# A change to a kernel

A Trainium2 kernel in raw Bass. Each change is traced through the code before it is run; then its result is given, and at the end why.

## The inputs

From the reference program:

~~~python
kernel_name = 'mk_hybrid_d1_jaxref_r8_48b586'
~~~

The reference program's inputs, by name, type and shape:

~~~text
L0_attn_a_x: float32 [8, 256, 512]
L0_attn_a_Win: float32 [64, 512]
L0_attn_a_bin: float32 [64]
L0_attn_a_ln1_w: float32 [4, 64]
L0_attn_a_ln1_b: float32 [4, 64]
L0_attn_a_phz_re: float32 [4, 64]
L0_attn_a_phz_im: float32 [4, 64]
L0_attn_a_lc_re: float32 [4, 64]
L0_attn_a_lc_im: float32 [4, 64]
L0_attn_a_sc_lin: float32 [4, 64]
L0_attn_a_ln2_w: float32 [4, 64]
L0_attn_a_ln2_b: float32 [4, 64]
L0_attn_a_W1: float32 [4, 256, 64]
L0_attn_a_b1: float32 [4, 256]
L0_attn_a_W2: float32 [4, 64, 256]
L0_attn_a_b2: float32 [4, 64]
L0_attn_a_lnl_w: float32 [64]
L0_attn_a_lnl_b: float32 [64]
L0_attn_a_Wout: float32 [512, 64]
L0_attn_a_bout: float32 [512]
L0_attn_b_Wq: float32 [4096, 512]
L0_attn_b_Wk: float32 [1024, 512]
L0_attn_b_Wv: float32 [1024, 512]
L0_attn_b_Wo: float32 [512, 4096]
L0_attn_b_q_norm_w: float32 [128]
L0_attn_b_k_norm_w: float32 [128]
L0_ffn_gate_w: float32 [1792, 512]
L0_ffn_gate_su: float32 [1792, 4]
L0_ffn_gate_sv: float32 [4, 512]
L0_ffn_up_w: float32 [1792, 512]
L0_ffn_up_su: float32 [1792, 4]
L0_ffn_up_sv: float32 [4, 512]
L0_ffn_down_w: float32 [512, 1792]
L0_ffn_down_su: float32 [512, 4]
L0_ffn_down_sv: float32 [4, 1792]
~~~

## The kernel

This version passes the check below. Parts that the changes do not touch are left out, as marked.

~~~python
from contextlib import ExitStack
import math
import numpy as np
import concourse.bass as bass
from concourse import mybir
F32 = mybir.dt.float32
F32R = mybir.dt.float32r
ALU = mybir.AluOpType
ACT = mybir.ActivationFunctionType
AX = mybir.AxisListType
P = 128
BATCH, SEQ, DM = 8, 256, 512
TOK = BATCH * SEQ
NT = TOK // P
KC = DM // P
BLK = 512
TPB = BLK // P
NBLK = TOK // BLK
DEPTH, DIM, DFF = 4, 64, 256
FC = DFF // P
NG2 = P // DIM
INNER, RANK = 1792, 4
IC = INNER // P
HEADS, KVH, HD = 32, 8, 128
GRP = HEADS // KVH
STILES = SEQ // P
SC = P + SEQ
UNITS = KVH * BATCH
KVQ = 2 * HD + GRP * HD
LN_EPS, RMS_EPS = 1e-5, 1e-6
NEG_INF = -1e30
SLOPE0 = 2 ** (-2 ** (-(math.log2(HEADS) - 3)))
SLOPES = [float(np.float32(SLOPE0 * SLOPE0 ** i)) for i in range(HEADS)]
VEC = {}
# ... lines 35 to 38 left out
NVEC = sum(w for _, w in VEC.values())
PASSES = ((0, 0), (0, 1), (1, 0))
SB_BASE, SB_TOP = 16512, 229344
WSLOTS = 3
NORMS = 2 * DEPTH + 1
LEVELS = SEQ.bit_length() - 1
def counts(events):
    return {e: n + 1 for n, e in enumerate(events)}
class Steps:
    def __init__(self, pools):
        self.steps, self.pools = {}, pools
    def add(self, key, engine, us, after=(), urgent=5, takes=None, leaves=None):
        self.steps[key] = (engine, us, [a if isinstance(a[0], tuple) else (a, None) for a in after], urgent, takes, leaves)
# ... lines 52 to 63 left out
        self.place, self.before, holder = {}, {}, {}
# ... lines 65 to 103 left out
def hybrid_block(nc, x_in, win, vecs, b1, w1, w2, wout, bout, ffn_w, lr_long, lr_short, wqkv, wo, qk_w, out, weff_gu, weff_dn):
    with ExitStack() as ctx:
        cursor, placed = {"keep": SB_BASE}, {}
        def place(where, name, shape, dt=F32):
            at = cursor[where]
            cursor[where] = at + (math.prod(shape[1:]) * 4 + 31) // 32 * 32
            assert cursor[where] <= SB_TOP, (name, cursor[where])
            placed[name] = at
            return nc.alloc_sbuf_tensor_at(name, shape, dt, offset=at)
        def over(name, shape, dt, first):
            return nc.alloc_sbuf_tensor_at(name, shape, dt, offset=placed[first])
        def sem(name):
            return ctx.enter_context(nc.semaphore(name))
        pe, act, dve, pool, sp = nc.tensor, nc.scalar, nc.vector, nc.gpsimd, nc.sync
        psum = ctx.enter_context(nc.psum_tensor("psum", [P, 8, 512], F32))
# ... lines 119 to 151 left out
        scale_mm, aux_free, row_done, tile_mm, tile_hi = (sem(n) for n in (
            "scale_mm", "aux_free", "row_done", "tile_mm", "tile_hi"))
        gu_hi, gu_lo, dn_hi, dn_lo = (sem(n) for n in ("gu_hi", "gu_lo", "dn_hi", "dn_lo"))
        gate_mm, up_mm, dn_mm, dn_part = (sem(n) for n in ("gate_mm", "up_mm", "dn_mm", "dn_part"))
        gate_done, d_done, d_hi, d_lo, fx_done = (sem(n) for n in ("gate_done", "d_done", "d_hi", "d_lo", "fx_done"))
        a_row, a_tile, a_thi, a_tlo = (sem(n) for n in ("a_row", "a_tile", "a_thi", "a_tlo"))
        kv_mm, k_sq, k_rs0, k_rs, v_hi, v_lo, k_sc, kT_mm, kT_hi, kT_lo = (sem(n) for n in (
            "kv_mm", "k_sq", "k_rs0", "k_rs", "v_hi", "v_lo", "k_sc", "kT_mm", "kT_hi", "kT_lo"))
        q_mm, q_sq, q_ss, q_rs0, q_rs, q_sc, qT_mm, qT_hi, qT_lo = (sem(n) for n in (
            "q_mm", "q_sq", "q_ss", "q_rs0", "q_rs", "q_sc", "qT_mm", "qT_hi", "qT_lo"))
        sc_mm, biased_done, exp_done, rsum_done, prob_done = (sem(n) for n in (
            "sc_mm", "biased_done", "exp_done", "rsum_done", "prob_done"))
        pT_mm, pT_hi, pT_lo, at_mm, oT_hi, oT_lo, o_mm, o_add = (sem(n) for n in (
            "pT_mm", "pT_hi", "pT_lo", "at_mm", "oT_hi", "oT_lo", "o_mm", "o_add"))
        wkv_hi, wkv_lo, wo_hi, wo_lo = (sem(n) for n in ("wkv_hi", "wkv_lo", "wo_hi", "wo_lo"))
        wq_hi, wq_lo = [sem(f"wq_hi{h}") for h in range(2)], [sem(f"wq_lo{h}") for h in range(2)]
        rel_done, mask_done, alibi_done, kw_done = (sem(n) for n in ("rel_done", "mask_done", "alibi_done", "kw_done"))
        def sb1(name, shape, dt=F32):
            return place("phase1", name, shape, dt)
        win_c = sb1("win_c", [P, KC, DIM])
        vec = sb1("vec", [P, NVEC])
        vec_c = sb1("vec_c", [P, NVEC])
        b1_sb = sb1("b1_sb", [P, DEPTH, FC])
        w1_sb = sb1("w1_sb", [P, DEPTH, DFF])
        w2_c = sb1("w2_c", [P, DEPTH * FC, DIM])
# ... lines 177 to 186 left out
        NS = NBLK
        SETS = 2
        SW = BLK // NG2
        SJ = SW // P
# ... lines 191 to 195 left out
        def ffn_buffers(where, tag):
            head = "ffn2_head" if tag == "b" else where
            d = {}
            d["wgu"] = [place(where if s else head, f"wgu{s}{tag}", [P, 2, 2 * DM], F32R) for s in range(WSLOTS)]
            d["wdn"] = [place(where if s else head, f"wdn{s}{tag}", [P, 2, DM], F32R) for s in range(WSLOTS)]
            d["xn"] = place(where, f"xn{tag}", [P, 2, DM])
            d["xT"] = [[place(where, f"xT{s}{part}{tag}", [P, KC, BLK], F32R) for part in "hl"] for s in range(2)]
            d["gate"] = place(where, f"gate{tag}", [P, 2, BLK])
            d["d"] = place(where, f"d{tag}", [P, BLK])
            d["dT"] = [[place(where, f"dT{s}{part}{tag}", [P, BLK], F32R) for part in "hl"] for s in range(2)]
            return d
        F1 = ffn_buffers("phase1", "a")
        FB = [F1, None]
        LR_ROWS = 3 * RANK
# ... lines 210 to 215 left out
        STACK_XT = (0, 1, 1, 0)
# ... lines 217 to 220 left out
            def pe_step(key, us, after, takes=None, leaves=None):
                o.add(key, "pe", us * slow, after, urg, takes, leaves)
            def step(key, engine, us, after, leaves=None):
                o.add(key, engine, us, after, urg, None, leaves if leaves and not lead else None)
# ... lines 225 to 274 left out
        def set_up_steps(o):
# ... lines 276 to 297 left out
            for t in range(NT):
                T = t // TPB
# ... lines 300 to 304 left out
        def norm_steps(o, r, T, made):
            for t in range(T * TPB, (T + 1) * TPB):
                late = r == 2
                o.add(("ln", r, t), "dve", 0.86, [made[t % TPB]] + ([("ln", r, t - 1)] if ("ln", r, t - 1) in o.steps else []), 8 if late else 2)
            o.add(("inv", r, T), "pool", 1.3, [("ln", r, (T + 1) * TPB - 1)] + (
                [("inv", r, T - 1)] if ("inv", r, T - 1) in o.steps else []), 8 if late else 2)
        def block_steps(o, p, T):
            for j in range(TPB):
                last = [("frow", T, j - 1) if j else ("frow", T - 1, TPB - 1)] if T or j else []
                free = [("up", (T - 1) * IC - 1, 1)] if T >= 2 else []
                if p == 0 and T < 3:
                    free.append(("proj", (0, 2, 3)[T], 0))
                o.add(("frow", T, j), "dve", 0.55, ([("inv", 1, T)] if p == 0 else [("inv", 3, T)] if T else []) + last + free,
                      1, ("row", 1))
                o.add(("fxT", T, j), "pe", 0.45, [("frow", T, j)] + ([("fxT", *last[0][1:])] if last else []), 1, ("bank", 1),
                      ("frow", T, j))
                o.add(("fxhi", T, j), "act", 0.6, [("fxT", T, j)], 1)
                o.add(("fxlo", T, j), "dve", 0.69, [("fxhi", T, j)], 1, None, ("fxT", T, j))
# ... lines 323 to 395 left out
        PLAN = (first, second)
        GATE, UP, DOWN, AUX = 0, 1, 2, (6, 7)
        OWN, SUM, PREP = (2, 3), 4, 5
        STACK_PE = ("xT", "proj", "var", "rtr", "idc", "conv", "w1", "idw", "w2", "out")
        STACK_ACT = ("xc", "sq", "silu", "hid")
        STACK_DVE = ("row", "h", "eps", "yn", "ur", "zr", "zi", "pr", "xadd")
        STACK_POOL = ("rstd", "ui", "pi", "bout")
        def stack_counts(engine, names):
            return [counts(e for name, a, b in order1[engine] if name in names and a == s
                           for e in ([(name, b, 0), (name, b, 1)] if name in ("hid", "xadd") else [(name, b)]))
                    for s in range(NS)]
        ON_PE, ON_ACT = stack_counts("pe", STACK_PE), stack_counts("act", STACK_ACT)
        ON_DVE, ON_POOL = stack_counts("dve", STACK_DVE), stack_counts("pool", STACK_POOL)
        aux_freed = counts((p, *k) for p, o in enumerate((order1, order3)) for k in o["dve"] if k[0] in ("smul", "fxlo"))
        loads = [(0, n) for n in range(IC, NBLK * IC)] + [(1, n) for n in range(NBLK * IC)]
        def load_value(p, n):
            return 16 * ([e for e in loads if e[1] % WSLOTS == n % WSLOTS].index((p, n)) + 1)
        def chunk(p, n):
            return p * NBLK * IC + n
        def fresh(p, n):
            return p == 0 and n < IC
        def wait_bank(p, key):
            for name, a, b in PLAN[p].before.get(key, ()):
                if name in ("smul", "fxlo"):
                    pe.wait_ge(aux_free, aux_freed[p, name, a, b])
                elif name == "hid":
                    pe.wait_ge(stk_act[a], ON_ACT[a][name, b, FC - 1])
                elif name == "xc":
                    pe.wait_ge(stk_act[a], ON_ACT[a][name, b])
                elif name == "xadd":
                    pe.wait_ge(stk_dve[a], ON_DVE[a][name, b, NG2 - 1])
                else:
                    pe.wait_ge(stk_dve[a], ON_DVE[a][name, b])
        def wait_row(p, key):
            for name, a, j in PLAN[p].before[key]:
                if name == "fxT":
                    dve.wait_ge(tile_mm, 4 * (p * NBLK + a) + j + 1)
                else:
                    dve.wait_ge(stk_pe[a], ON_PE[a][name, j])
            return row_buffer(p, key)
        def row_buffer(p, key):
            return FB[p]["xn"][:, PLAN[p].place[key], :]
        def spare(p, key):
            return AUX[PLAN[p].place[key]]
        def col(name, layer=None):
            a, w = VEC[name]
            return vec[:, a:a + w] if layer is None else vec[:, a + layer:a + layer + 1]
        def col_c(name, layer=0):
            a, w = VEC[name]
            return vec_c[:, a + layer:a + layer + 1]
        cols = {n: i for i, n in enumerate(("m", "a", "b", "q", "z", "ri", "c1", "s1", "r", "rho", "t0", "t1", "t2",
                                            "za", "zb", "absi"))}
        def C(n):
            return sm[:, cols[n], :]
        def mm3(out_ap, pairs, start=True, stop=True):
            n, last = 0, len(pairs) * len(PASSES) - 1
            for stat, mov in pairs:
                for a, b in PASSES:
                    ins = pe.matmul(out_ap, stat[a], mov[b], start=start and n == 0, stop=stop and n == last)
                    n += 1
            return ins
        def stack_bank(s, name, n):
            if s > 0:
                return spare(0, (name, s, n))
            if name in ("conv", "w2"):
                return SUM
            return OWN[{"xT": n % 2, "proj": 0, "var": 1, "rtr": 0}[name]]
        def pair_bank(s, name, n):
            if s > 0:
                return AUX[0]
            return OWN[0] if name == "w1" or n == 0 else SUM
        xv = x_in.rearrange("(t p) d -> p t d", p=P)
        def fetch(n):
            if n >= 2:
                sp.wait_ge(gu_lo, n - 1)
                sp.wait_ge(dn_lo, n - 1)
            else:
                sp.wait_ge(lr_lo_done, 2)
            sp.dma_start(stage[:, n % 2, :], ffn_w[n]).then_inc(raw_in[n % 2], 16)
        def load_gu(p, n):
            T, i = divmod(n, IC)
            r = n % WSLOTS
            if p == 0 and T == 1:
                sp.wait_ge(gu_out[i % WSLOTS], 16 * (i // WSLOTS + 1))
            if p == 0 and n - WSLOTS < IC:
                sp.wait_ge(gu_out[r], 16 * ((n - WSLOTS) // WSLOTS + 1))
            if n >= WSLOTS:
                sp.wait_ge(up_mm, chunk(p, n - WSLOTS) + 1)
            elif n == 0:
                sp.wait_ge(wo_lo, 2 * KVH)
            sp.dma_start(FB[p]["wgu"][r][:].bitcast(F32), weff_gu[i]).then_inc(gu_in[r], 16)
        def load_dn(p, n):
            T, i = divmod(n, IC)
            r = n % WSLOTS
            if p == 0 and T == 1:
                sp.wait_ge(dn_out[i % WSLOTS], 16 * (i // WSLOTS + 1))
            if p == 0 and n - WSLOTS < IC:
                sp.wait_ge(dn_out[r], 16 * ((n - WSLOTS) // WSLOTS + 1))
            if n >= WSLOTS:
                sp.wait_ge(dn_mm, chunk(p, n - WSLOTS) + 1)
            elif n == 0:
                sp.wait_ge(wo_lo, 2 * KVH)
            sp.dma_start(FB[p]["wdn"][r][:].bitcast(F32), weff_dn[i]).then_inc(dn_in[r], 16)
# ... lines 499 to 531 left out
        def pool_ln_inverse(r, T):
            a, b = T * TPB, (T + 1) * TPB
            pool.wait_ge(ln_done[r], b)
            pool.tensor_scalar(ln_var[:, a:b], ln_mv[:, a:b, 1], LN_EPS, None, ALU.add).then_inc(inv_half, 1)
            inverses.append(r)
            pool.wait_ge(inv_half, len(inverses))
            pool.tensor_tensor(ln_rstd[:, a:b], ln_var[:, a:b], mneg_half[:, 0:b - a], ALU.pow).then_inc(inv_done[r], 1)
        inverses = []
        REST = slice(1, DEPTH)
        def pool_phase1():
# ... lines 542 to 559 left out
            def table(k):
# ... lines 561 to 575 left out
                pool.wait_ge(tab_pool, n_tab + 3)
                pool.tensor_tensor(c1, c1, ta, ALU.subtract).then_inc(tab_pool, 1)
                pool.wait_ge(tab_pool, n_tab + 4)
                pool.tensor_tensor(s1, s1, tb, ALU.add).then_inc(tab_pool, 1)
# ... lines 580 to 609 left out
        def act_ffn(p, what, a, b):
            F = FB[p]
            if what == "guhi":
                r = a % WSLOTS
                act.wait_ge(aux_free, aux_freed[0, "smul", a, 1])
                if a >= WSLOTS:
                    act.wait_ge(up_mm, a - WSLOTS + 1)
                    act.wait_ge(gu_out[r], 16 * (a // WSLOTS))
                act.activation(F["wgu"][r][:, 0, :], stage[:, a % 2, 0:2 * DM], ACT.Copy).then_inc(gu_hi, 1)
            elif what == "dnhi":
                r = a % WSLOTS
                act.wait_ge(aux_free, aux_freed[0, "smul", a, 2])
                if a >= WSLOTS:
                    act.wait_ge(dn_mm, a - WSLOTS + 1)
                    act.wait_ge(dn_out[r], 16 * (a // WSLOTS))
                act.activation(F["wdn"][r][:, 0, :], stage[:, a % 2, 2 * DM:], ACT.Copy).then_inc(dn_hi, 1)
            elif what == "gsilu":
                g = chunk(p, a)
# ... lines 628 to 633 left out
            elif what == "dhi":
                g = chunk(p, a)
                act.wait_ge(d_done, g + 1)
                if a >= 2:
                    act.wait_ge(dn_mm, g - 1)
                act.activation(F["dT"][a % 2][0][:], F["d"][:], ACT.Copy).then_inc(d_hi, 1)
            elif what == "fxhi":
                act.wait_ge(tile_mm, 4 * (p * NBLK + a) + b + 1)
# ... lines 642 to 649 left out
        def act_phase1():
# ... lines 651 to 660 left out
            for what, a, b in order1["act"]:
# ... lines 662 to 670 left out
                elif what == "xc":
# ... lines 672 to 676 left out
                    act.activation(stack_xT[STACK_XT[a]][:, :, b * P:(b + 1) * P],
                                   psum[:, stack_bank(a, "xT", b), :].rearrange("p (k c) -> p k c", k=KC),
                                   ACT.Copy).then_inc(stk_act[a], 1)
                elif what == "sq":
                    l, odd = divmod(b, 2)
# ... lines 682 to 730 left out
        def dve_rows(dst, r, t):
            dve.wait_ge(inv_done[r], t // TPB + 1)
            return dve.tensor_scalar(dst, x[:, t, :], ln_mv[:, t, 0:1], ln_rstd[:, t:t + 1], ALU.subtract, ALU.mult)
        def dve_ffn(p, what, a, b):
            F = FB[p]
# ... lines 736 to 739 left out
            elif what == "fxlo":
                dve.wait_ge(tile_hi, 4 * (p * NBLK + a) + b + 1)
                c_ = slice(b * P, (b + 1) * P)
                dve.tensor_tensor(F["xT"][a % 2][1][:, :, c_],
                                  psum[:, spare(p, ("fxT", a, b)), :].rearrange("p (k c) -> p k c", k=KC),
                                  F["xT"][a % 2][0][:, :, c_].bitcast(F32), ALU.subtract).then_inc(aux_free, 1)
            elif what == "smul":
                part = stage[:, a % 2, b * DM:(b + 1) * DM]
                dve.wait_ge(scale_mm, 3 * a + b + 1)
                dve.wait_ge(raw_in[a % 2], 16 * (a // 2 + 1))
                dve.tensor_tensor(part, part, psum[:, spare(p, ("scale", a, b)), :], ALU.mult).then_inc(aux_free, 1)
            elif what == "gulo":
                dve.wait_ge(gu_hi, a + 1)
                w = F["wgu"][a % WSLOTS]
                dve.tensor_tensor(w[:, 1, :], stage[:, a % 2, 0:2 * DM], w[:, 0, :].bitcast(F32),
                                  ALU.subtract).then_inc(gu_lo, 1)
            elif what == "dnlo":
                dve.wait_ge(dn_hi, a + 1)
                w = F["wdn"][a % WSLOTS]
                dve.tensor_tensor(w[:, 1, :], stage[:, a % 2, 2 * DM:], w[:, 0, :].bitcast(F32),
                                  ALU.subtract).then_inc(dn_lo, 1)
            elif what == "d":
                g = chunk(p, a)
# ... lines 763 to 767 left out
            elif what == "dlo":
                dve.wait_ge(d_hi, chunk(p, a) + 1)
                dT = F["dT"][a % 2]
                dve.tensor_tensor(dT[1][:], F["d"][:], dT[0][:].bitcast(F32), ALU.subtract).then_inc(d_lo, 1)
            elif what == "fx":
                t = a * TPB + b
# ... lines 774 to 779 left out
        FOLD = counts(k for k in order1["dve"] if k[0] == "fold")
        n_step = [0]
        def step(ins):
            ins.then_inc(prep_dve, 1)
            n_step[0] += 1
            dve.wait_ge(prep_dve, n_step[0])
# ... lines 786 to 801 left out
        def dve_root():
            dve.wait_ge(inv_abs, 1)
            dve.wait_ge(base_done, 1)
            step(dve.tensor_tensor(C("t0"), C("ri"), C("ri"), ALU.mult))
            step(dve.tensor_tensor(C("t0"), C("t0"), C("q"), ALU.mult))
            step(dve.tensor_scalar(C("t0"), C("t0"), -0.5, 1.5, ALU.mult, ALU.add))
            step(dve.tensor_tensor(C("ri"), C("ri"), C("t0"), ALU.mult))
            step(dve.tensor_tensor(C("c1"), C("a"), C("ri"), ALU.mult))
            step(dve.tensor_tensor(C("s1"), C("b"), C("ri"), ALU.mult))
            step(dve.tensor_tensor(C("r"), C("q"), C("ri"), ALU.mult))
            dve.tensor_tensor(C("r"), C("r"), C("m"), ALU.mult).then_inc(rho_in, 1)
# ... lines 813 to 828 left out
        def dve_table(k):
# ... lines 830 to 840 left out
            dve.wait_ge(tab0_dve, 4 * k + 1)
            dve.scalar_tensor_tensor(out=c1, in0=c0, scalar=cn, in1=ta, op0=ALU.mult, op1=ALU.subtract).then_inc(tab0_dve, 1)
            dve.wait_ge(tab0_dve, 4 * k + 2)
            dve.scalar_tensor_tensor(out=s1, in0=s0, scalar=cn, in1=tb, op0=ALU.mult, op1=ALU.add).then_inc(tab0_dve, 1)
        def dve_scan_start():
            dve.wait_ge(rho_in, 1)
            step(dve.tensor_tensor(C("t0"), C("c1"), col("lc_re"), ALU.mult))
            step(dve.tensor_tensor(C("t1"), C("s1"), col("lc_im"), ALU.mult))
            step(dve.tensor_tensor(C("za"), C("t0"), C("t1"), ALU.subtract))
            step(dve.tensor_tensor(C("t0"), C("c1"), col("lc_im"), ALU.mult))
            step(dve.tensor_tensor(C("t1"), C("s1"), col("lc_re"), ALU.mult))
            step(dve.tensor_tensor(C("zb"), C("t0"), C("t1"), ALU.add))
            dve.tensor_scalar(C("zb"), C("zb"), -1.0, None, ALU.mult).then_inc(scan0_done, 1)
        def dve_centred(w, n):
            step(dve.tensor_reduce(means[:, 0:n], w, AX.X, ALU.add))
            step(dve.tensor_scalar(means[:, 0:n], means[:, 0:n], 1.0 / DIM, None, ALU.mult))
            return dve.tensor_tensor(w, w, means[:, 0:n].rearrange("p (n o) -> p n o", o=1).broadcast_to([P, n, DIM]),
                                     ALU.subtract)
# ... lines 859 to 887 left out
        def dve_phase1():
            dve.memset(long_raw, 0.0).then_inc(zero_done, 1)
            step(dve.memset(sm[:], 0.0))
            for what, a, b in order1["dve"]:
# ... lines 892 to 908 left out
                elif what == "lr" and a == 2:
                    dve.wait_ge(lr_hi_done, 1)
                    dve.tensor_tensor(long_st[32:64, :], long_raw[32:64, :], long_st[32:64, :].bitcast(F32),
                                      ALU.subtract).then_inc(lr_lo_done, 1)
                elif what == "lr" and a == 3:
                    dve.wait_ge(lr_hi_done, 2)
                    dve.tensor_tensor(short_st[64:96, :, :], short_raw[64:96, :, :], short_st[64:96, :, :].bitcast(F32),
                                      ALU.subtract).then_inc(lr_lo_done, 1)
                elif what == "row":
                    dve_rows(wait_row(0, (what, a, b)), 0, a * TPB + b).then_inc(stk_dve[a], 1)
# ... lines 919 to 978 left out
        def pe_ffn(p, what, a, b):
            F = FB[p]
# ... lines 981 to 1043 left out
        def pe_phase1():
            pe.wait_ge(const_done, 10)
            for what, a, b in order1["pe"]:
# ... lines 1047 to 1049 left out
                if what == "vecc":
                    pe.wait_ge(vec_in, 16 * NG2)
                    pe.matmul(psum[:, PREP, 0:NVEC], center[:], vec[:], start=True, stop=True).then_inc(fold_mm, 1)
                elif what == "b1f":
                    pe.wait_ge(small_in, 16 * 3)
# ... lines 1055 to 1060 left out
                elif what == "boutf":
                    pe.wait_ge(wout_in, 16 * 3)
                    pe.wait_ge(fold_dve, FOLD["fold", 3, 0])
                    pe.matmul(psum[:, PREP, :], col("lnl_b")[0:DIM].broadcast_to([DIM, P]), wout_sb[0:DIM, :], start=True,
                              stop=True).then_inc(fold_mm, 1)
                elif what == "xT":
                    pe.wait_ge(stk_dve[a], ON_DVE[a]["row", b])
# ... lines 1068 to 1098 left out
                elif what == "idc":
                    pe.wait_ge(stk_dve[a], ON_DVE[a]["h", 2 * b])
                    pe.matmul(psum[:, SUM, 0:SW], ident[:], hres[q][:], start=True, stop=False).then_inc(stk_pe[a], 1)
                elif what == "conv":
                    pe.wait_ge(fold_dve, FOLD["fold", 1, 0])
# ... lines 1104 to 1107 left out
                    pe.matmul(psum[:, bank, 0:SW], center_s[:, b, :], buf_b[q][:], start=False,
                              stop=True).then_inc(stk_pe[a], 1)
                elif what == "w1":
                    pe.wait_ge(fold_dve, FOLD["fold", 2, 0])
# ... lines 1112 to 1119 left out
                elif what == "idw":
                    pe.wait_ge(stk_dve[a], ON_DVE[a]["h", 2 * b + 1])
                    pe.matmul(psum[:, SUM, 0:SW], ident[:], hres[q][:], start=True, stop=False).then_inc(stk_pe[a], 1)
                elif what == "w2":
                    pe.wait_ge(fold_dve, FOLD["fold", 4, 0])
# ... lines 1125 to 1143 left out
        def phase1_over(engine):
            engine.wait_ge(dn_mm, NBLK * IC)
            engine.wait_ge(d_hi, NBLK * IC)
            engine.wait_ge(fx_done, NT)
            engine.wait_ge(inv_done[2], NBLK - 1)
        sp_phase1()
        pool_phase1()
        act_phase1()
        dve_phase1()
        pe_phase1()
        for engine in (pe, act, dve, pool):
            phase1_over(engine)
        FB[1] = ffn_buffers("phase3", "b")
        def sb2(name, shape, dt=F32):
            return place("phase2", name, shape, dt)
        axT = [sb2(f"axT_{p}", [P, KC, TOK], F32R) for p in "hl"]
        wkvq = [sb2(f"wkvq_{p}", [P, KC, KVQ], F32R) for p in "hl"]
        wo_s = [sb2(f"wo_{p}", [P, GRP, DM], F32R) for p in "hl"]
        qT = [sb2(f"qT_{p}", [P, GRP, SEQ], F32R) for p in "hl"]
        kT = [sb2(f"kT_{p}", [P, SEQ], F32R) for p in "hl"]
        vv = [[sb2(f"v{s}_{p}", [P, STILES, HD], F32R) for p in "hl"] for s in range(2)]
        oT = [sb2(f"oT_{p}", [P, GRP, SEQ], F32R) for p in "hl"]
        q_tok = sb2("q_tok", [P, STILES, GRP * HD])
        k_tok = sb2("k_tok", [P, STILES, HD])
        squares = sb2("squares", [P, GRP * HD])
        biased = sb2("biased", [P, 2, SC])
        prob = sb2("prob", [P, GRP, SC])
        pT = [sb2(f"pT_{p}", [P, 2, SC], F32R) for p in "hl"]
        xn_a = sb2("xn_a", [P, DM])
        alibi = sb2("alibi", [P, GRP, SC])
        rel = sb2("rel", [P, SC])
        future = sb2("future", [P, SC])
        qkw = sb2("qkw", [P, 2, HD])
        kw = sb2("kw", [P, HD])
        ss_q = sb2("ss_q", [P, STILES, GRP])
        r_q = sb2("r_q", [P, STILES, GRP])
        ss_k = sb2("ss_k", [P, STILES])
        r_k = sb2("r_k", [P, STILES])
        nmax = sb2("nmax", [P, GRP, STILES])
        esum = sb2("esum", [P, GRP, STILES])
        rsum = sb2("rsum", [P, GRP, STILES])
        KV, QB, WO = 4, (5, 6), 7
        PART = ((0, P), (P, SC))
        order2 = [("rows", 0, 0), ("skv", 0, 0), ("xT", 0, QB[0]), ("rows", 1, 0), ("sq", 0, 1), ("xT", 1, QB[1]),
                  ("sq", 0, 0), ("kw", 0, 0), ("kv", 0, 0), ("ksc", 0, 0), ("lwo", 0, 0), ("rel", 0, 0)]
        for t in range(STILES):
            order2 += [("q", 0, t), ("rows", STILES + t, 0), ("xT", STILES + t, WO), ("qsc", 0, t)]
        order2 += [("kT", 0, 0), ("qT", 0, 0), ("qT", 0, 1), ("mask", 0, 0)] + [("alibi", 0, hd) for hd in range(GRP)]
        AHEAD = 2
        for u in range(UNITS):
            g, b = divmod(u, BATCH)
            nxt = u + 1 < UNITS
            last_proj = b == BATCH - 2 and g + 1 < KVH
            fresh_t = [t for t in range((u + AHEAD) * STILES, (u + AHEAD + 1) * STILES) if t < NT]
            if u < TPB:
                order2.append(("ln", (2, NT - TPB + u), 1))
# ... lines 1200 to 1247 left out
        FIRST_Q = {("sq", 0, 0)}
        wo_bank = [e for e in order2 if (e[0] == "xT" and e[2] == WO) or (e[0] == "out" and e[2] == 1)]
        def wait_spare(e):
            n = wo_bank.index(e)
            if n:
                what, a, b = wo_bank[n - 1]
                if what == "xT":
                    pe.wait_ge(a_tlo, a + 1)
                else:
                    pe.wait_ge(o_add, STILES * a + 2)
# ... lines 1258 to 1275 left out
        def split_kv_parts():
            src = stage[:].rearrange("p a (k n) -> p (a k) n", n=KVQ)[:, :, 0:2 * HD]
            return src, wkvq[0][:, :, 0:2 * HD], wkvq[1][:, :, 0:2 * HD]
        def split_q_parts(half):
            k = slice(half * KC // 2, (half + 1) * KC // 2)
            src = stage[:, half, :].rearrange("p (k n) -> p k n", n=KVQ)[:, :, 2 * HD:]
            return src, wkvq[0][:, k, 2 * HD:], wkvq[1][:, k, 2 * HD:]
        def split_wo_parts(half):
            hs = slice(half * GRP // 2, (half + 1) * GRP // 2)
            src = stage[:, half, 0:GRP // 2 * DM].rearrange("p (h n) -> p h n", n=DM)
            return src, wo_s[0][:, hs, :], wo_s[1][:, hs, :]
        def act_phase2():
            for what, a, b in order2:
                if what == "skv":
# ... lines 1290 to 1293 left out
                    src, hi, lo = split_kv_parts()
                    act.activation(hi, src, ACT.Copy).then_inc(wkv_hi, 1)
                elif what == "sq":
                    act.wait_ge(kvq_in[b], 16 * (a + 1))
                    if a:
                        act.wait_ge(q_mm, STILES * BATCH * a)
                    src, hi, lo = split_q_parts(b)
                    act.activation(hi, src, ACT.Copy).then_inc(wq_hi[b], 1)
                elif what == "swo":
                    act.wait_ge(wo_in[b], 16 * (a + 1))
                    if a:
                        act.wait_ge(o_mm, STILES * BATCH * a)
                    src, hi, lo = split_wo_parts(b)
                    act.activation(hi, src, ACT.Copy).then_inc(wo_hi, 1)
                elif what == "xT":
                    act.wait_ge(a_tile, a + 1)
                    act.activation(axT[0][:, :, a * P:(a + 1) * P], psum[:, b, :].rearrange("p (k c) -> p k c", k=KC),
                                   ACT.Copy).then_inc(a_thi, 1)
                elif what == "kv":
                    kv = psum[:, KV, :].rearrange("p (t n) -> p t n", t=STILES)
                    act.wait_ge(kv_mm, a + 1)
                    if a:
                        act.wait_ge(k_rs0, a)
                        act.wait_ge(q_ss, STILES * a)
                    for t in range(STILES):
                        act.activation(squares[:, t * HD:(t + 1) * HD], kv[:, t, 0:HD], ACT.Square,
                                       accum_out=ss_k[:, t:t + 1]).then_inc(k_sq, 1)
                    if a >= 2:
                        act.wait_ge(at_mm, 2 * (a - 1))
                    act.activation(vv[a % 2][0][:], kv[:, :, HD:2 * HD], ACT.Copy).then_inc(v_hi, 1)
                elif what == "kT":
                    act.wait_ge(kT_mm, a + 1)
                    if a:
                        act.wait_ge(sc_mm, GRP * a)
                    act.activation(kT[0][:], psum[:, KV, 0:SEQ], ACT.Copy).then_inc(kT_hi, 1)
                elif what == "q":
                    n = STILES * a + b
                    act.wait_ge(q_mm, n + 1)
                    act.wait_ge(k_sq, STILES * (a + 1))
                    if n:
                        act.wait_ge(q_ss, n)
                    act.activation(squares[:], psum[:, QB[b], :], ACT.Square).then_inc(q_sq, 1)
                elif what == "qT":
                    act.wait_ge(qT_mm, STILES * a + b + 1)
                    if a:
                        act.wait_ge(sc_mm, GRP * a)
                    act.activation(qT[0][:, :, b * P:(b + 1) * P], psum[:, QB[b], :].rearrange("p (h c) -> p h c", h=GRP),
                                   ACT.Copy).then_inc(qT_hi, 1)
                elif what == "sc":
                    n = GRP * a + b
                    for t in range(STILES):
                        lo, hi = PART[t]
                        act.wait_ge(biased_done, STILES * n + t + 1)
                        if a and t == 0:
                            act.wait_ge(pT_mm, n - GRP + 1)
                            act.wait_ge(rsum_done, n - GRP + 1)
                        act.activation(prob[:, b, lo:hi], biased[:, b % 2, lo:hi], ACT.Exp, bias=nmax[:, b, t:t + 1],
                                       scale=-1.0, accum_out=esum[:, b, t:t + 1]).then_inc(exp_done, 1)
                elif what == "pT":
                    n = GRP * a + b
                    act.wait_ge(pT_mm, n + 1)
                    if n >= 2:
                        act.wait_ge(at_mm, n // 2)
                    act.activation(pT[0][:, b % 2, :], psum[:, b, 0:SC], ACT.Copy).then_inc(pT_hi, 1)
                elif what == "at":
                    act.wait_ge(at_mm, 2 * a + b + 1)
                    if a and b == 0:
                        act.wait_ge(o_mm, STILES * a)
                    act.activation(oT[0][:, 2 * b:2 * b + 2, :], psum[:, 2 * b, :].rearrange("p (h c) -> p h c", h=2),
                                   ACT.Copy).then_inc(oT_hi, 1)
        def pool_phase2():
            for what, a, b in order2:
                if what == "inv":
                    pool_ln_inverse(a, b)
                elif what == "skv" and a:
                    src, hi, lo = split_kv_parts()
                    pool.wait_ge(wkv_hi, a + 1)
                    pool.tensor_tensor(lo, src, hi.bitcast(F32), ALU.subtract).then_inc(wkv_lo, 1)
                elif what == "sq" and (what, a, b) not in FIRST_Q:
                    src, hi, lo = split_q_parts(b)
                    pool.wait_ge(wq_hi[b], a + 1)
                    pool.tensor_tensor(lo, src, hi.bitcast(F32), ALU.subtract).then_inc(wq_lo[b], 1)
                elif what == "swo":
                    src, hi, lo = split_wo_parts(b)
                    pool.wait_ge(wo_hi, 2 * a + b + 1)
                    pool.tensor_tensor(lo, src, hi.bitcast(F32), ALU.subtract).then_inc(wo_lo, 1)
                elif what == "rel":
                    pool.iota(rel[:, 0:P], [[1, P]], base=0, channel_multiplier=-1,
                              allow_small_or_imprecise_dtypes=True).then_inc(rel_done, 1)
                    pool.iota(rel[:, P:], [[1, SEQ]], base=-P, channel_multiplier=-1,
                              allow_small_or_imprecise_dtypes=True).then_inc(rel_done, 1)
                elif what == "kv":
                    pool.wait_ge(k_sq, STILES * (a + 1))
# ... lines 1387 to 1405 left out
        def dve_phase2():
            n_alibi = 0
            for what, a, b in order2:
# ... lines 1409 to 1414 left out
                elif what == "skv" and a == 0:
                    src, hi, lo = split_kv_parts()
                    dve.wait_ge(wkv_hi, 1)
                    dve.tensor_tensor(lo, src, hi.bitcast(F32), ALU.subtract).then_inc(wkv_lo, 1)
                elif what == "sq" and (what, a, b) in FIRST_Q:
                    src, hi, lo = split_q_parts(b)
                    dve.wait_ge(wq_hi[b], 1)
                    dve.tensor_tensor(lo, src, hi.bitcast(F32), ALU.subtract).then_inc(wq_lo[b], 1)
                elif what == "xT":
                    c_ = slice(a * P, (a + 1) * P)
                    dve.wait_ge(a_thi, a + 1)
                    dve.tensor_tensor(axT[1][:, :, c_], psum[:, b, :].rearrange("p (k c) -> p k c", k=KC),
                                      axT[0][:, :, c_].bitcast(F32), ALU.subtract).then_inc(a_tlo, 1)
                elif what == "kw":
                    dve.wait_ge(qkw_in, 16)
# ... lines 1430 to 1433 left out
                elif what == "alibi":
                    dve.wait_ge(mask_done, 1)
                    if a:
                        dve.wait_ge(biased_done, STILES * (GRP * (a * BATCH - 1) + b + 1))
                    dve.scalar_tensor_tensor(out=alibi[:, b, :], in0=rel[:], scalar=SLOPES[a * GRP + b], in1=future[:],
                                             op0=ALU.mult, op1=ALU.add).then_inc(alibi_done, 1)
                elif what == "kv":
                    kv = psum[:, KV, :].rearrange("p (t n) -> p t n", t=STILES)
                    v = vv[a % 2]
                    dve.wait_ge(v_hi, a + 1)
                    dve.tensor_tensor(v[1][:], kv[:, :, HD:2 * HD], v[0][:].bitcast(F32), ALU.subtract).then_inc(v_lo, 1)
                elif what == "ksc":
                    kv = psum[:, KV, :].rearrange("p (t n) -> p t n", t=STILES)
                    dve.wait_ge(k_rs, a + 1)
                    if a == 0:
                        dve.wait_ge(kw_done, 1)
                    else:
                        dve.wait_ge(kT_mm, a)
                    for t in range(STILES):
                        ins = dve.scalar_tensor_tensor(out=k_tok[:, t, :], in0=kv[:, t, 0:HD], scalar=r_k[:, t:t + 1],
                                                       in1=kw[:], op0=ALU.mult, op1=ALU.mult)
                    ins.then_inc(k_sc, 1)
                elif what == "kT":
                    dve.wait_ge(kT_hi, a + 1)
                    dve.tensor_tensor(kT[1][:], psum[:, KV, 0:SEQ], kT[0][:].bitcast(F32), ALU.subtract).then_inc(kT_lo, 1)
                elif what == "q":
                    n = STILES * a + b
                    dve.wait_ge(q_sq, n + 1)
                    if a:
                        dve.wait_ge(q_rs, n - 1)
                    dve.tensor_reduce(ss_q[:, b, :], squares[:].rearrange("p (h d) -> p h d", h=GRP), AX.X,
                                      ALU.add).then_inc(q_ss, 1)
                elif what == "qsc":
                    n = STILES * a + b
                    dve.wait_ge(q_rs, n + 1)
                    if a:
                        dve.wait_ge(qT_mm, n - 1)
# ... lines 1471 to 1473 left out
                                      ALU.mult).then_inc(q_sc, 1)
                elif what == "qT":
                    dve.wait_ge(qT_hi, STILES * a + b + 1)
                    c_ = slice(b * P, (b + 1) * P)
                    dve.tensor_tensor(qT[1][:, :, c_], psum[:, QB[b], :].rearrange("p (h c) -> p h c", h=GRP),
                                      qT[0][:, :, c_].bitcast(F32), ALU.subtract).then_inc(qT_lo, 1)
                elif what == "sc":
                    n = GRP * a + b
                    dve.wait_ge(sc_mm, n + 1)
                    dve.wait_ge(alibi_done, GRP * (a // BATCH) + b + 1)
                    if n >= 2:
                        dve.wait_ge(exp_done, STILES * (n - 1))
                    for t in range(STILES):
                        lo, hi = PART[t]
                        dve.tensor_tensor_reduce(biased[:, b % 2, lo:hi], psum[:, b, lo:hi], alibi[:, b, lo:hi], -1.0, 3e38,
                                                 ALU.add, ALU.min, nmax[:, b, t:t + 1]).then_inc(biased_done, 1)
                elif what == "norm":
                    n = GRP * a + b
                    dve.wait_ge(exp_done, STILES * (n + 1))
                    if a:
                        dve.wait_ge(prob_done, STILES * (n - GRP + 1))
                    dve.reciprocal(rsum[:, b, :], esum[:, b, :]).then_inc(rsum_done, 1)
                elif what == "pT":
                    dve.wait_ge(pT_hi, GRP * a + b + 1)
                    dve.tensor_tensor(pT[1][:, b % 2, :], psum[:, b, 0:SC], pT[0][:, b % 2, :].bitcast(F32),
                                      ALU.subtract).then_inc(pT_lo, 1)
                elif what == "at":
                    hs = slice(2 * b, 2 * b + 2)
                    dve.wait_ge(oT_hi, 2 * a + b + 1)
                    dve.tensor_tensor(oT[1][:, hs, :], psum[:, 2 * b, :].rearrange("p (h c) -> p h c", h=2),
                                      oT[0][:, hs, :].bitcast(F32), ALU.subtract).then_inc(oT_lo, 1)
                elif what == "out":
                    tile = (a % BATCH) * STILES + b
                    dve.wait_ge(o_mm, STILES * a + b + 1)
                    dve.tensor_tensor(x[:, tile, :], x[:, tile, :], psum[:, (1, WO)[b], :], ALU.add).then_inc(o_add, 1)
        def pe_phase2():
            for what, a, b in order2:
# ... lines 1511 to 1517 left out
                elif what == "kv":
                    g, batch = divmod(a, BATCH)
                    pe.wait_ge(wkv_lo, g + 1)
                    pe.wait_ge(a_tlo, min((batch + 1) * STILES if g == 0 else NT, NT))
                    if a:
                        pe.wait_ge(kT_lo, a)
                    for t in range(STILES):
                        tile = batch * STILES + t
# ... lines 1526 to 1555 left out
                elif what == "sc":
                    n = GRP * a + b
                    pe.wait_ge(kT_lo, a + 1)
                    pe.wait_ge(qT_lo, STILES * (a + 1))
                    if a:
                        if b == 0:
                            pe.wait_ge(oT_lo, 2 * a - 1)
                        elif b == 1:
                            pe.wait_ge(o_add, STILES * a - 1)
                        elif b == 2:
                            pe.wait_ge(oT_lo, 2 * a)
                        else:
                            pe.wait_ge(pT_lo, GRP * a)
                    for t in range(STILES):
                        lo, hi = PART[t]
                        q_ = slice(t * P, (t + 1) * P)
                        ins = mm3(psum[:, b, lo:hi], [((qT[0][:, b, q_], qT[1][:, b, q_]),
                                                       (kT[0][:, 0:hi - lo], kT[1][:, 0:hi - lo]))])
                    ins.then_inc(sc_mm, 1)
                elif what == "pT":
                    n = GRP * a + b
                    pe.wait_ge(prob_done, STILES * (n + 1))
                    for k in range(SC // P):
                        ins = pe.transpose(psum[:, b, k * P:(k + 1) * P], prob[:, b, k * P:(k + 1) * P], ident[:])
                    ins.then_inc(pT_mm, 1)
                elif what == "at":
                    v = vv[a % 2]
                    both = psum[:, 2 * b, :].rearrange("p (h c) -> p h c", h=2)
                    pe.wait_ge(v_lo, a + 1)
                    pe.wait_ge(pT_lo, GRP * a + 2 * b + 2)
                    mm3(both, [((v[0][:, 0, :], v[1][:, 0, :]), (pT[0][:, :, 0:SEQ], pT[1][:, :, 0:SEQ]))], stop=False)
                    mm3(both[:, :, P:SEQ], [((v[0][:, 1, :], v[1][:, 1, :]), (pT[0][:, :, SEQ:], pT[1][:, :, SEQ:]))],
                        start=False).then_inc(at_mm, 1)
                elif what == "out":
                    g = a // BATCH
# ... lines 1591 to 1603 left out
        def phase2_over(engine):
            engine.wait_ge(o_mm, STILES * UNITS)
            engine.wait_ge(oT_hi, 2 * UNITS)
            engine.wait_ge(o_add, STILES * UNITS)
            engine.wait_ge(prob_done, STILES * GRP * UNITS)
            engine.wait_ge(inv_done[3], 1)
# ... lines 1610 to 1635 left out
        def pool_phase3():
            for what, a, b in order3["pool"]:
                if what == "inv":
                    pool_ln_inverse(a, b)
# ... lines 1640 to 1647 left out
def kernel(**inputs):
# ... lines 1649 to 1658 left out
    def in_out(w):
        return w.reshape(IC, P, KC, P).transpose(0, 3, 2, 1).reshape(IC, P, DM)
# ... lines 1661 to 1664 left out
    def by_group(w, n):
        return w.reshape(KVH, n, KC, P).transpose(0, 3, 2, 1)
# ... lines 1667 to 1672 left out
    for name, v in (("x", x), ("win", win), ("vecs", vecs), ("b1", b1), ("w1", w1), ("w2", w2), ("wout", wout),
# ... lines 1674 to 1677 left out
        args.append(nc.dram_tensor(name, arrays[name].shape, F32, kind="ExternalInput").ap())
    args.append(nc.dram_tensor("out", (TOK, DM), F32, kind="ExternalOutput").ap())
    args.append(nc.dram_tensor("weff_gu", (IC, P, 2, 2 * DM), F32, kind="Internal").ap())
    args.append(nc.dram_tensor("weff_dn", (IC, P, 2, DM), F32, kind="Internal").ap())
# ... lines 1682 to 1685 left out
~~~

## The check

Each version is built for the chip and then run in the instruction-level simulator with its race detector on. The run must end, and the outputs must be finite and agree with the reference within bounds. A version can fail by a data race, a semaphore race, a deadlock, NaN or inf, wrong values, a read of memory that it has not written, or a refusal by the build. The simulator fills memory that was never written with NaN and refuses most reads of bytes that still belong to an earlier tile.

## Change 1, to the kernel above

~~~diff
--- before.py
+++ after.py
@@ -161,6 +161,7 @@
             "q_mm", "q_sq", "q_ss", "q_rs0", "q_rs", "q_sc", "qT_mm", "qT_hi", "qT_lo"))
         sc_mm, biased_done, exp_done, rsum_done, prob_done = (sem(n) for n in (
             "sc_mm", "biased_done", "exp_done", "rsum_done", "prob_done"))
+        low_done = sem("low_done")
         pT_mm, pT_hi, pT_lo, at_mm, oT_hi, oT_lo, o_mm, o_add = (sem(n) for n in (
             "pT_mm", "pT_hi", "pT_lo", "at_mm", "oT_hi", "oT_lo", "o_mm", "o_add"))
         wkv_hi, wkv_lo, wo_hi, wo_lo = (sem(n) for n in ("wkv_hi", "wkv_lo", "wo_hi", "wo_lo"))
@@ -1160,13 +1161,15 @@
         wkvq = [sb2(f"wkvq_{p}", [P, KC, KVQ], F32R) for p in "hl"]
         wo_s = [sb2(f"wo_{p}", [P, GRP, DM], F32R) for p in "hl"]
         qT = [sb2(f"qT_{p}", [P, GRP, SEQ], F32R) for p in "hl"]
-        kT = [sb2(f"kT_{p}", [P, SEQ], F32R) for p in "hl"]
+        kT_both = sb2("kT", [P, 2, SEQ], F32R)
+        kT = [kT_both[:, part, :] for part in range(2)]
         vv = [[sb2(f"v{s}_{p}", [P, STILES, HD], F32R) for p in "hl"] for s in range(2)]
         oT = [sb2(f"oT_{p}", [P, GRP, SEQ], F32R) for p in "hl"]
         q_tok = sb2("q_tok", [P, STILES, GRP * HD])
         k_tok = sb2("k_tok", [P, STILES, HD])
         squares = sb2("squares", [P, GRP * HD])
         biased = sb2("biased", [P, 2, SC])
+        low_bias = sb2("low_bias", [P, 2, P])
         prob = sb2("prob", [P, GRP, SC])
         pT = [sb2(f"pT_{p}", [P, 2, SC], F32R) for p in "hl"]
         xn_a = sb2("xn_a", [P, DM])
@@ -1184,6 +1187,7 @@
         rsum = sb2("rsum", [P, GRP, STILES])
         KV, QB, WO = 4, (5, 6), 7
         PART = ((0, P), (P, SC))
+        TILE_ORDER = (1, 0)
         order2 = [("rows", 0, 0), ("skv", 0, 0), ("xT", 0, QB[0]), ("rows", 1, 0), ("sq", 0, 1), ("xT", 1, QB[1]),
                   ("sq", 0, 0), ("kw", 0, 0), ("kv", 0, 0), ("ksc", 0, 0), ("lwo", 0, 0), ("rel", 0, 0)]
         for t in range(STILES):
@@ -1325,7 +1329,7 @@
                     act.wait_ge(kT_mm, a + 1)
                     if a:
                         act.wait_ge(sc_mm, GRP * a)
-                    act.activation(kT[0][:], psum[:, KV, 0:SEQ], ACT.Copy).then_inc(kT_hi, 1)
+                    act.activation(kT[0], psum[:, KV, 0:SEQ], ACT.Copy).then_inc(kT_hi, 1)
                 elif what == "q":
                     n = STILES * a + b
                     act.wait_ge(q_mm, n + 1)
@@ -1341,10 +1345,10 @@
                                    ACT.Copy).then_inc(qT_hi, 1)
                 elif what == "sc":
                     n = GRP * a + b
-                    for t in range(STILES):
+                    for nth, t in enumerate(TILE_ORDER):
                         lo, hi = PART[t]
-                        act.wait_ge(biased_done, STILES * n + t + 1)
-                        if a and t == 0:
+                        act.wait_ge(biased_done, STILES * n + nth + 1)
+                        if a and nth == 0:
                             act.wait_ge(pT_mm, n - GRP + 1)
                             act.wait_ge(rsum_done, n - GRP + 1)
                         act.activation(prob[:, b, lo:hi], biased[:, b % 2, lo:hi], ACT.Exp, bias=nmax[:, b, t:t + 1],
@@ -1455,7 +1459,7 @@
                     ins.then_inc(k_sc, 1)
                 elif what == "kT":
                     dve.wait_ge(kT_hi, a + 1)
-                    dve.tensor_tensor(kT[1][:], psum[:, KV, 0:SEQ], kT[0][:].bitcast(F32), ALU.subtract).then_inc(kT_lo, 1)
+                    dve.tensor_tensor(kT[1], psum[:, KV, 0:SEQ], kT[0].bitcast(F32), ALU.subtract).then_inc(kT_lo, 1)
                 elif what == "q":
                     n = STILES * a + b
                     dve.wait_ge(q_sq, n + 1)
@@ -1483,10 +1487,14 @@
                     dve.wait_ge(alibi_done, GRP * (a // BATCH) + b + 1)
                     if n >= 2:
                         dve.wait_ge(exp_done, STILES * (n - 1))
-                    for t in range(STILES):
-                        lo, hi = PART[t]
-                        dve.tensor_tensor_reduce(biased[:, b % 2, lo:hi], psum[:, b, lo:hi], alibi[:, b, lo:hi], -1.0, 3e38,
-                                                 ALU.add, ALU.min, nmax[:, b, t:t + 1]).then_inc(biased_done, 1)
+                    if n >= 2:
+                        dve.wait_ge(biased_done, STILES * (n - 1))
+                    dve.tensor_tensor(low_bias[:, b % 2, :], psum[:, b, SC:SC + P], alibi[:, b, 0:P], ALU.add).then_inc(low_done, 1)
+                    dve.tensor_tensor_reduce(biased[:, b % 2, P:SC], psum[:, b, P:SC], alibi[:, b, P:SC], -1.0, 3e38,
+                                             ALU.add, ALU.min, nmax[:, b, 1:2]).then_inc(biased_done, 1)
+                    dve.wait_ge(low_done, n + 1)
+                    dve.tensor_tensor_reduce(biased[:, b % 2, 0:P], psum[:, b, 0:P], low_bias[:, b % 2, :], -1.0, 3e38,
+                                             ALU.add, ALU.min, nmax[:, b, 0:1]).then_inc(biased_done, 1)
                 elif what == "norm":
                     n = GRP * a + b
                     dve.wait_ge(exp_done, STILES * (n + 1))
@@ -1566,12 +1574,10 @@
                             pe.wait_ge(oT_lo, 2 * a)
                         else:
                             pe.wait_ge(pT_lo, GRP * a)
-                    for t in range(STILES):
-                        lo, hi = PART[t]
-                        q_ = slice(t * P, (t + 1) * P)
-                        ins = mm3(psum[:, b, lo:hi], [((qT[0][:, b, q_], qT[1][:, b, q_]),
-                                                       (kT[0][:, 0:hi - lo], kT[1][:, 0:hi - lo]))])
-                    ins.then_inc(sc_mm, 1)
+                    mm3(psum[:, b, P:SC], [((qT[0][:, b, P:SEQ], qT[1][:, b, P:SEQ]), (kT[0], kT[1]))])
+                    apart = psum[:, b, :].rearrange("p (n c) -> p n c", c=P)[:, 0:SC // P + 1:SC // P, :]
+                    pe.matmul(apart, qT[0][:, b, 0:P], kT_both[:, :, 0:P], start=True, stop=False)
+                    pe.matmul(psum[:, b, 0:P], qT[1][:, b, 0:P], kT[0][:, 0:P], start=False, stop=True).then_inc(sc_mm, 1)
                 elif what == "pT":
                     n = GRP * a + b
                     pe.wait_ge(prob_done, STILES * (n + 1))
~~~

### Trace

1. The hunks in order.
- New semaphore `low_done`.
- `kT` becomes two AP views of one tile `kT_both` [P, 2, SEQ] F32R. New tile `low_bias` [P, 2, P] F32.
- `TILE_ORDER = (1, 0)`.
- ACT `kT` writes `kT[0]`.
- ACT `sc` visits t=1, then t=0, and waits by `nth`.
- DVE `kT` writes `kT[1]`.
- DVE `sc`: a wait on `biased_done`, an add of PSUM columns 384:512 and alibi into `low_bias`, the reduce of t=1, a wait on `low_done`, then the reduce of t=0 from columns 0:128 and `low_bias`.
- PE `sc`: `mm3` on columns 128:384, a two-block matmul `apart`, one closing matmul on 0:128 carrying `sc_mm`.

2. Space. `kT_both` takes 2*256*4 = 2048 B, the same as the two old tiles. `low_bias` adds 1024 B. Phase 2 in bytes: axT 65536, wkvq 24576, wo 16384, qT 8192, kT 2048, vv 4096, oT 8192, q_tok 4096, k_tok 1024, squares 2048, biased 3072, low_bias 1024, prob 6144, pT 6144, xn_a 2048, alibi 6144, rel and future 3072, qkw 1024, kw 512, seven small ones 224. The sum is 165600. The window is 229344 - 16512 = 212832. `x` appears to be 16*512*4 = 32768 and `stage` 2*1536*4 = 12288, which gives 210656 and leaves 2176 B for ident, the layer norm statistics and other kept constants. Those allocations and the phase 2 base are left out, so the total cannot be completed. The printed lines show no overflow, but the margin is narrow.

3. Does `apart` name the right columns? `psum[:, b, :]` rearranged with c=128 gives n=4. The slice `0:SC // P + 1:SC // P` is 0:4:3, so blocks 0 and 3: columns 0:128 and 384:512. The output is [P, 2, 128]. The moving operand `kT_both[:, :, 0:P]` is [P, 2, 128], and the stationary one is [P, 128]. There are 256 columns inside one 2 KiB bank, and dim 0 is the partition on all three. Inputs are F32R in SBUF and the output is fp32 PSUM, so the instruction is legal.

4. Is the arithmetic complete? `PASSES` are hi*hi, hi*lo, lo*hi. Columns 128:384 take all three for query tile 1 against 256 keys. For query tile 0, block 0 receives qhi*khi and block 3 qhi*klo; then `qT[1][:, b, 0:P]` with `kT[0][:, 0:P]` adds qlo*khi onto block 0. DVE forms block3 + alibi, then block0 + that. All three products and the bias appear once. For masked entries, -1e30 absorbs the small part, as before. Only the rounding order moves.

5. Do the written bits agree? The `mm3` on 128:384 runs to its end first. `apart` has start=True: per the Trainium skill's PSUM page this clears bits over the whole bank but not data, so 128:384 keep their finished sums. It then overwrites blocks 0 and 3 and sets their bits. The last matmul, start=False on 0:128, finds them set and accumulates. Nothing accumulates on 128:384 afterwards. The matmul that writes block 3 has stop=False; the same page says `last_mm` has no observable effect on hardware, so on the chip its value stands complete.

6. Does block 3 clash with another user of the bank? Bank b also holds pT in 0:384, `at` over all 512 columns in banks 0 and 2, and `out` in bank 1.
- Unit 0: b=0..3 has no earlier phase 2 score, and all readers of the new values wait `sc_mm` >= n+1.
- Unit 1, b=0: PE waits `oT_lo` >= 1, the DVE read of bank 0. b=1: `o_add` >= 1, bank 1. b=2: `oT_lo` >= 2, bank 2. b=3: `pT_lo` >= 4, the last read of bank 3.
- Unit 31, b=3 waits `pT_lo` >= 124 by the same rule.

The new DVE read of block 3 finishes before DVE passes `low_done` >= n+1, hence before the t=0 reduce, the exp, prob and the transposes that overwrite the bank. PE's transpose waits `prob_done` >= 2*(n+1), behind both exps. That chain closes the bank conflict.

7. Is `low_bias` safe in both directions? Write to read: `dve.wait_ge(low_done, n + 1)` stands between, needed because DVE order does not make a read after write safe. Reuse: n=0 and 1 use slots 0 and 1. At n=2 DVE waits `biased_done` >= 2, both reduces of n=0. At n=5 it waits 8, all of n=0..3. At n=1023 it waits 2044. All those increments belong to already issued DVE instructions, so no deadlock arises. Only one producer of `low_done` is in flight per wait, so n+1 is unambiguous.

8. Does ACT pair each value with its tile? DVE increments `biased_done` first for t=1 (2n+1), then t=0 (2n+2). ACT waits 2n+1 for t=1 and 2n+2 for t=0. DVE is a strict FIFO, with a `low_done` wait between the two that concerns only the earlier add. `nmax[:, b, 1:2]` and `0:1` match ACT's `nmax[:, b, t:t + 1]`. Reuse of `biased[:, b % 2]` still rests on `exp_done` >= 2*(n-1), covering n-2; `nmax[b]` was last read at n-4.

9. Does the reversed order hurt prob, esum or the consumers? With `nth == 0` the waits `pT_mm` >= n-3 and `rsum_done` >= n-3 precede both exps of prob[b], now t=1 first. DVE `norm` waits `exp_done` >= 2*(n+1), both tiles. PE's transpose waits both `prob_done`. Pool's scaling of prob is in lines left out, so whether it waits on a partial `exp_done` cannot be seen.

10. Are alibi, kT and qT reuse still covered? The next group's alibi waits `biased_done` for that head of the last unit; the low add's read finished before the t=0 reduce was issued, so it is included. ACT `kT` and `qT` wait `sc_mm` >= 4a; the increment is on the last matmul of the head and the tensor engine completes matmuls in program order, so the `kT_both` reads are over. PE waits `kT_lo` >= a+1, which follows `kT_hi`, so both halves are written before `apart`.

11. Operand legality on DVE: the add has one PSUM input and one SBUF input, and so does each reduce. All start at partition 0 and are fp32, so neither the PSUM input limit nor the quadrant hazard applies. `kT[0]` is already an AP, as `hi.bitcast(F32)` elsewhere is applied to an AP, so dropping `[:]` is consistent.

12. Weighing. No fault follows from the printed lines. The riskiest new access is the DVE read of columns 384:512, closed by `sc_mm` before it and by `dve.wait_ge(low_done, n + 1)` leading into the exp and transpose chain. The has_written question is closed by `apart` setting block 0 before the start=False matmul. The remaining doubt is the narrow space margin and the unseen Pool lines. The forecast is a pass.

Verdict before the run: it passes the check (chance of passing: 85 in 100).

### Result

The version passed the check. It also gave the right result on a Trainium2 chip.

## Why change 1 passed

A near version failed with a data race:

~~~text
RaceCondition: Single-core race (core 0)
WRITE(low_bias_6552) without proper synchronization with prior op READ(low_bias_6552) which is DVE instruction #669, but this WRITE is only synchronized with DVE instructions through #666.
[cut]
~~~

From that version to this one:

~~~diff
--- before.py
+++ after.py
@@ -1170,5 +1170,5 @@
         squares = sb2("squares", [P, GRP * HD])
         biased = sb2("biased", [P, 2, SC])
-        low_bias = sb2("low_bias", [P, P])
+        low_bias = sb2("low_bias", [P, 2, P])
         prob = sb2("prob", [P, GRP, SC])
         pT = [sb2(f"pT_{p}", [P, 2, SC], F32R) for p in "hl"]
@@ -1488,9 +1488,11 @@
                     if n >= 2:
                         dve.wait_ge(exp_done, STILES * (n - 1))
-                    dve.tensor_tensor(low_bias[:], psum[:, b, SC:SC + P], alibi[:, b, 0:P], ALU.add).then_inc(low_done, 1)
+                    if n >= 2:
+                        dve.wait_ge(biased_done, STILES * (n - 1))
+                    dve.tensor_tensor(low_bias[:, b % 2, :], psum[:, b, SC:SC + P], alibi[:, b, 0:P], ALU.add).then_inc(low_done, 1)
                     dve.tensor_tensor_reduce(biased[:, b % 2, P:SC], psum[:, b, P:SC], alibi[:, b, P:SC], -1.0, 3e38,
                                              ALU.add, ALU.min, nmax[:, b, 1:2]).then_inc(biased_done, 1)
                     dve.wait_ge(low_done, n + 1)
-                    dve.tensor_tensor_reduce(biased[:, b % 2, 0:P], psum[:, b, 0:P], low_bias[:], -1.0, 3e38,
+                    dve.tensor_tensor_reduce(biased[:, b % 2, 0:P], psum[:, b, 0:P], low_bias[:, b % 2, :], -1.0, 3e38,
                                              ALU.add, ALU.min, nmax[:, b, 0:1]).then_inc(biased_done, 1)
                 elif what == "norm":
~~~

The easiest place to break is the new scratch `low_bias`. DVE writes it, and the t=0 `tensor_tensor_reduce` reads it in the same head, so reuse by a later head must be ordered against that read.

The near version had one `[P, P]` slot. The add of head n overwrote what the last reduce of head n-1 read. `dve.wait_ge(exp_done, STILES * (n - 1))` reaches only head n-2, and `low_done` counts adds, not that reduce. The message says this: a WRITE of `low_bias` against a READ by DVE #669, synchronized only through #666. The pair is likely consecutive heads.

`[P, 2, P]` with `b % 2` moves the reuse to head n-2, and `dve.wait_ge(biased_done, STILES * (n - 1))` covers both reduces of that head. The `exp_done` wait likely implies the same, since ACT waits `biased_done` before each exp; the slots without the added wait are not run. That DVE order alone does not count is the message's rule.

In PSUM, `apart` with `start=True` clears the bank's bits but not the data (PSUM page). The finished columns 128:384 survive, and block 0 is set before the `start=False` matmul. `sc_mm` sits on the last matmul, and matmuls complete in order.

The trace in hindsight. The forecast was right. Step 7 decided the reuse of `low_bias`; steps 5 and 6 closed the PSUM side. Step 7 has one false count: "n=1023 ... 2044". `UNITS` is 64 and `GRP` is 4, so the last head is n=255 and its wait is 2 * 254 = 508; the argument is unchanged. The step 2 sum, 165600 B, recounts correctly. The pass settles its open doubt about space and step 9's doubt about the Pool lines. Step 6 also leaned on the left-out place where `prob_done` is incremented.

To carry over. When a change adds a scratch tile that one engine writes and reads in every loop trip, check that a wait before each write covers the last read of that same slot, counting how many trips back the waits reach.
